# A change to a kernel

A Trainium2 kernel in raw Bass. Each change is traced through the code before it is run; then its result is given, and at the end why.

## The inputs

From the reference program:

~~~python
kernel_name = 'mk_adaln_ffn_d2_seqx_r8_70a462'
~~~

The reference program's inputs, by name, type and shape:

~~~text
x: float32 [128, 32, 256]
itok_B_1_198: int32 [128]
itok_Bx257_0_4111: int32 [128, 257]
itok_B_37_3939: int32 [128]
L0_cond_weights: float32 [200, 32, 32]
L0_ffn_gate_weight: float32 [8, 256]
L0_ffn_gate_lora_A: float32 [16, 256]
L0_ffn_gate_lora_B: float32 [8, 16]
L0_ffn_gate_up_proj: float32 [8, 256, 256]
L0_ffn_down_proj: float32 [8, 128, 256]
L0_ffn_gup_lora_A: float32 [8, 16, 256]
L0_ffn_gup_lora_B: float32 [8, 256, 16]
L0_ffn_down_lora_A: float32 [8, 16, 128]
L0_ffn_down_lora_B: float32 [8, 256, 16]
L1_cond_Wq: float32 [256, 256]
L1_cond_Wk: float32 [128, 256]
L1_cond_Wv: float32 [128, 256]
L1_cond_Wo: float32 [256, 256]
L1_cond_q_norm_scale: float32 [32]
L1_cond_k_norm_scale: float32 [32]
L1_cond_k_blocks: float32 [4112, 4, 16, 32]
L1_cond_v_blocks: float32 [4112, 4, 16, 32]
L1_ffn_w_router: float32 [2, 256]
L1_ffn_w_fc: float32 [2, 1024, 256]
L1_ffn_w_proj: float32 [2, 256, 1024]
~~~

## The kernel

This version passes the check below. Parts that the changes do not touch are left out, as marked.

~~~python
from contextlib import ExitStack
import numpy as np
import concourse.bass as bass
from concourse import mybir
from concourse.alu_op_type import AluOpType as ALU
F32 = mybir.dt.float32
I32 = mybir.dt.int32
ACT = mybir.ActivationFunctionType
AX = mybir.AxisListType
P = 128
B, T, D = 128, 32, 256
NT = B * T // P
BT = P // T
NX = 5
E0, I0, R0 = 8, 128, 16
E1, H1 = 2, 1024
N0 = (2 * B * T + E0 * (P - 1)) // P + 1
N1 = (B * T + E1 * (P - 1)) // P
H, G, HD = 8, 4, 32
KW = G * HD
BLK, NBLK, NPHYS = 16, 257, 4112
WIN = 128
NR = 11
NE = 3
QR = 4
KR = (WIN + T + QR - 1) // QR + 1
NK = QR * KR
OFF = WIN + QR - 2
KP = 64 + KR
RING = 8
KV_LAG = 10
NG = B // 8
NH = H + G
RW = D + 2
QK = NH * HD
SCALE = 256.0 ** -0.5
EPS = 1e-6
BIG = 65536.0
TWO_PI = 2 * np.pi
# ... lines 40 to 42 left out
def constants():
    at, cols, n = {}, [], 0
    p = np.arange(P)
    def put(name, a):
        nonlocal n
        a = np.broadcast_to(np.asarray(a, np.float32), (P, np.shape(a)[-1]))
        at[name] = (n, n + a.shape[1])
        cols.append(a)
        n += a.shape[1]
# ... lines 52 to 64 left out
    put("quad", np.tile(np.arange(QR), NR)[None, :])
# ... lines 66 to 73 left out
    def __init__(self, eng, sem):
        self.eng, self.sem, self.base, self.n = eng, sem, 0, 0
    def mark(self, ins):
        self.n += 1
        ins.then_inc(self.sem, 1)
    def join(self):
        self.eng.wait_ge(self.sem, self.base + self.n)
    def link(self, ins):
        self.mark(ins)
        self.join()
    def enter(self, k, per_round):
        self.start = self.base + self.n
        self.base, self.n, self.per_round = self.start + k * per_round, 0, per_round
    def leave(self, rounds):
        assert self.n == self.per_round, (self.n, self.per_round)
        self.base, self.n = self.start + rounds * self.per_round, 0
class Step:
    def __init__(self, s, r, q, n, unroll, full):
        self.s, self.r, self.q, self.n, self.unroll, self.full = s, r, q, n, unroll, full
    def has(self, off):
        return self.full or 0 <= self.s + off < self.n
    def slot(self, off=0):
        return (self.q + off) % self.unroll
    def turn(self, off=0):
        return self.r + (self.q + off) // self.unroll
def skewed(eng, n, unroll, lead, lag, chain=None, per_round=0):
    rounds = (n - lead - lag) // unroll
    for s in range(-lead, lag):
        yield Step(s, s // unroll, s % unroll, n, unroll, False)
    with eng.Fori(0, rounds) as k:
        if chain:
            chain.enter(k, per_round)
        for u in range(lag, lag + unroll):
            yield Step(k * unroll + u, k + u // unroll, u % unroll, n, unroll, True)
        if chain:
            chain.leave(rounds)
    for s in range(lag + rounds * unroll, n + lag):
        yield Step(s, s // unroll, s % unroll, n, unroll, False)
def unrolled(n, unroll, lead, lag):
    for s in range(-lead, n + lag):
        yield Step(s, s // unroll, s % unroll, n, unroll, False)
def wait(eng, sem, value):
    if isinstance(value, int):
        if value <= 0:
            return
    else:
        assert value.min_val >= 1, value.min_val
    eng.wait_ge(sem, value)
def col(ap, i, n=1):
    return ap[:, bass.ds(i, n)]
def build(nc, at, x, kv_lens, table, cond, consts, cond_w, gate_t, gate_a, gate_bt, gup, down, gup_a, gup_bt,
          down_a, down_bt, wqkv, wo, norm_scale, cache, router1, fc, proj, out):
    with ExitStack() as ctx:
        def sb(name, shape, dt=F32):
            return ctx.enter_context(nc.sbuf_tensor(name, shape, dt))
        def dram(name, shape, dt=F32):
            return nc.dram_tensor(name, shape, dt, kind="Internal").ap()
        def sem(name):
            return ctx.enter_context(nc.semaphore(name))
        def sems(name, n):
            return [sem(f"{name}{i}") for i in range(n)]
        bank = [ctx.enter_context(nc.psum_tensor(f"bank{i}", [P, 512], F32)) for i in range(8)]
# ... lines 136 to 142 left out
        rows = sb("rows", [P, NT * RW])
        fill1 = sb("fill1", [P, RW])
        qt = sb("qt", [P, NT * 2 * P])
        experts = sb("experts", [P, 8192])
        kvring = sb("kvring", [P, 8192])
# ... lines 148 to 171 left out
        slot_i = sb("slot_i", [P, 3 * NT], I32)
# ... lines 173 to 176 left out
        def c(name):
            a, b = at[name]
            return cst[:, a:b]
        ident = c("ident")
# ... lines 181 to 189 left out
        s_diag, s_er, s_cmp, s_cnt, s_turn, s_turned, s_idx = (sem(n) for n in (
            "diag_ready", "entry_rows_ready", "entry_compare_ready", "later_writers_counted", "turn_ready",
            "turned", "indices_ready"))
# ... lines 193 to 212 left out
        s_oh, s_rank, s_slot, s_m, s_me = (sem(n) for n in (
            "onehot_ready", "ranks_ready", "slots_ready", "margin_ready", "margin_exp_ready"))
# ... lines 215 to 237 left out
            "combined", "turned", "turned_copied", "projected", "squared", "v_copied", "mean_square", "root",
            "normed", "roped", "q_turned", "q_turned_copied"))
        pbank = [bank[2], bank[3], bank[6], bank[7]]
        kv = [kvring[:, k * 1024:k * 1024 + 1024] for k in range(RING)]
        sc = [work[:, 5456 + k * 2 * NK:5456 + (k + 1) * 2 * NK] for k in range(4)]
        pr = [work[:, 6768 + k * 2 * NK:6768 + (k + 1) * 2 * NK] for k in range(4)]
        mn, sm, ri = ([work[:, 8080 + k * 8 + j * 4:8084 + k * 8 + j * 4] for j in range(2)] for k in range(3))
        pn = [work[:, k * 1024:k * 1024 + 1024] for k in range(4)]
        pen = [work[:, 4096 + k * 168:4096 + k * 168 + NK] for k in range(4)]
        kt = [work[:, 4800 + k * 2 * NK:4800 + (k + 1) * 2 * NK] for k in range(2)]
        pt = [work[0:KP, 8192 + k * 512:8704 + k * 512] for k in range(4)]
        ot = [route[:, 1280 + k * 256:1536 + k * 256] for k in range(2)]
        qb = [cosine[:, k * 256:k * 256 + 256] for k in range(2)]
        junk = [sine[:, k * 256:k * 256 + 256] for k in range(2)]
        wdiff = wr1[:, 0:D]
        kbank, sbank, tbank, rbank, vbank = bank[0], bank[1:3], bank[3:5], bank[5], bank[6:8]
        NC = B // 2
        s4_in = sems("kv_rows_in", RING)
        s4_qb = sems("att_q_in", 2)
        s4_pen = sems("att_penalty_in", 4)
        s4_rr = sem("att_ranks_read")
# ... lines 259 to 296 left out
        onehot0, onehot1 = route[:, 1024:1280], route[:, 1024:1024 + 2 * E1]
        def stage3_drained(eng):
            eng.wait_ge(s3_tq, NT)
            for k in range(4):
                eng.wait_ge(s3_st[k], 16 * NT // 4)
                eng.wait_ge(s3_sc[k], 16 * NT // 4)
# ... lines 303 to 318 left out
            def store_y(g):
                sp.wait_ge(s1_yc, BT * g + BT)
                sp.dma_start(y_dram.rearrange("(i p) d -> p i d", p=P)[:, BT * g:BT * g + BT, :],
                             rows[:, BT * g * RW:(BT * g + BT) * RW].rearrange("p (i d) -> p i d", d=RW)[:, :, 0:D]).then_inc(s_yst, 16)
# ... lines 323 to 361 left out
            def fc_weights(tile):
                expert = nc.s_assert_within(sp.value_load(te1[0:1, tile:tile + 1]), 0, E1 - 1,
                                            skip_runtime_bounds_check_because="tile experts are clamped")
                wait(sp, s6_f, 2 * tile - 2)
                sp.dma_start(fc_s[tile % 2], fc[:, bass.ds(expert * 2048, 2048)]).then_inc(s6_fc[tile % 2], 16)
# ... lines 367 to 380 left out
        def _(pool):
            def gather(dst, src, index, done, bound=None):
                kw = {} if bound is None else {"bounds_check": bound, "oob_is_err": False}
                pool.indirect_dma_start(dst, None, src, bass.IndirectOffsetOnAxis(ap=index, axis=0), **kw).then_inc(done, 16)
            def scatter(dst, src, index, done, bound=None):
                kw = {} if bound is None else {"bounds_check": bound, "oob_is_err": False}
                pool.indirect_dma_start(dst, bass.IndirectOffsetOnAxis(ap=index, axis=0), src, None, **kw).then_inc(done, 16)
            pool.wait_ge(s_cond, 16)
            gather(cw_buffer, cond_w.rearrange("s c d -> s (c d)"), cond_i[:, 0:1], s_cwg)
            def stage_blocks(k):
                gather(block_buffer, cache_blocks, entry_i[:, k:k + 1], s_stg)
            def copy_blocks(k):
                pool.wait_ge(s_stg, 16 * (k + 1))
                pool.dma_start(copies_blocks[k], block_buffer).then_inc(s_stw, 16)
# ... lines 395 to 419 left out
            pool.wait_ge(s_stw, 16 * NE)
            def cached(i):
                wait(pool, s4_pv, 2 * (i - RING + 1))
                gather(kv[i % RING], cache_quads, read_i[:, i:i + 1], s4_in[i % RING], NPHYS * BLK // QR - 1)
            def written(i):
                pool.wait_ge(s4_in[i % RING], 32 * (i // RING) + 16)
                gather(kv[i % RING], copies_quads, read_i[:, B // 2 + i:B // 2 + i + 1], s4_in[i % RING], NE * B * BLK // QR - 1)
            for k in range(4):
                pool.wait_ge(s2_out[k], 16 * ((N0 + 3 - k) // 4))
            for i in range(NT + KV_LAG):
                if i < NT:
                    wait(pool, s3_c, i - 3)
                    for j in range(2):
                        gather(og[i % 4][j], slots0_out, slot_i[:, j * NT + i:j * NT + i + 1], s3_og[i % 4])
                t = i - KV_LAG
                if t >= 0:
                    if t == 0:
                        pool.wait_ge(s_idx, 1)
                    pool.wait_ge(s3_qk, t + 1)
                    pool.wait_ge(s3_v, t + 1)
                    scatter(copies, qkv[t % 4][:, 2 * P:512], dest_i[:, t:t + 1], s3_sc[t % 4],
                            NE * B * BLK - 1)
            for k in range(4):
                pool.wait_ge(s3_sc[k], 16 * NT // 4)
            for i in range(RING):
                cached(i)
            pool.wait_ge(s_zw1, 16)
            def scatter_tile(i):
                pool.wait_ge(s_slot, i // 2 + 2)
                pool.wait_ge(s4_wc, i + 1)
                scatter(slots1, rows[:, i * RW:i * RW + RW], slot_i[:, 2 * NT + i:2 * NT + i + 1], s_sc1)
            stage3_drained(pool)
            pool.wait_ge(s3_tqc, NT)
            for i in range(RING):
                written(i)
            for s in range(4, NC + 12):
                if s + 4 < NC:
                    cached(s + 4)
                if RING <= s + 3 < NC:
                    pool.wait_ge(s4_kt, s + 2)
                    written(s + 3)
                if s >= 14 and s % 4 in (2, 3):
                    wait(pool, s4_s, min(s + 2, NC))
                    scatter_tile(2 * ((s - 14) // 4) + s % 4 - 2)
            for k in range(4):
                pool.wait_ge(s3_st[k], 16 * NT // 4)
            token = lambda i: meta[i % 4][:, 0:1].bitcast(I32)
            for i in range(-2, N1):
                m = i + 2
                if m < N1:
                    pool.wait_ge(s6_in[m % 4], 16 * (m // 4) + 16)
                    wait(pool, s6_e, m - 3)
                    wait(pool, s6_st[m % 2], 16 * (m // 2 - 1))
                    pool.tensor_copy(meta[m % 4].bitcast(I32), ys[m % 4][:, D:RW].bitcast(I32)).then_inc(s6_m, 1)
                if 0 <= i + 1 < N1:
                    pool.wait_ge(s6_m, i + 2)
# ... lines 476 to 481 left out
        def _(act):
            ch = Chain(act, s_ac)
            for st in unrolled(NT, 4, 2, 1):
                if st.has(2):
                    tile = st.s + 2
                    act.wait_ge(s1_y, tile + 1)
                    act.activation(col(rows, tile * RW, D), bank[tile % 2][:, 0:D], ACT.Copy).then_inc(s1_yc, 1)
                if st.has(0):
                    act.wait_ge(s1_yt, st.s + 1)
                    wait(act, s1_lt, st.s // BT - 1)
                    act.activation(yt[st.s // BT % 2].rearrange("p (h i c) -> p h i c", h=2, i=BT)[:, :, st.q, :],
                                   bank[2 + st.s % 2][:, 0:D].rearrange("p (h c) -> p h c", h=2), ACT.Copy).then_inc(s1_ytc, 1)
                if st.s == 1:
                    act.dma_start(lora_gup_a, gup_a).then_inc(s_lora, 16)
# ... lines 496 to 527 left out
            for st in skewed(act, NT, 4, 2, 6):
                if st.has(1):
                    q = st.slot(1) % 2
                    act.wait_ge(s3_t, st.s + 2)
                    wait(act, s3_q, st.s)
                    act.activation(x1t[q], bank[q][:, 0:D], ACT.Copy).then_inc(s3_tc, 1)
                if st.has(-1):
                    q = st.slot(-1)
# ... lines 536 to 538 left out
                if st.has(-5):
                    act.wait_ge(s3_tq, st.s - 4)
                    act.activation(col(qt, (st.s - 5) * 2 * P, 2 * P).rearrange("p (b h t) -> p h b t", b=BT, h=2),
                                   bank[4 + st.slot(-5) % 2][:, 0:2 * P].rearrange("p (h b t) -> p h b t", h=2, b=BT),
                                   ACT.Copy, scale=-SCALE).then_inc(s3_tqc, 1)
                if st.has(-2):
                    q = st.slot(-2)
                    act.wait_ge(s3_q, st.s - 1)
                    wait(act, s3_sc[q], 16 * st.turn(-2))
                    act.activation(qkv[q][:, QK:512], pbank[q][:, QK:512], ACT.Copy).then_inc(s3_v, 1)
                    act.wait_ge(s3_ms, st.s - 1)
                    wait(act, s3_xn, st.s - 3)
                    act.activation(sd[q % 2], ms[q % 2], ACT.Sqrt, bias=c("eps"), scale=1.0 / HD).then_inc(s3_sd, 1)
            stage3_drained(act)
            def exponentials(st, q):
                k = 2 * (st.slot() % 2) + q
                act.wait_ge(s4_ttr, 4 * st.s + 2 * q + 2)
                if q == 0:
                    wait(act, s4_pn, st.s - 1)
                for g in range(2):
                    act.activation(pr[k][:, g * NK:g * NK + NK], sc[k][:, g * NK:g * NK + NK], ACT.Exp,
                                   bias=mn[k // 2][:, 2 * q + g:2 * q + g + 1], scale=-1.0,
                                   accum_out=sm[k // 2][:, 2 * q + g:2 * q + g + 1]).then_inc(s4_ex, 1)
            for st in skewed(act, NC, 8, 1, 8):
                if st.q % 2 == 1 and st.has(-5):
                    tile, t = 4 * st.turn(-5) + st.slot(-5) // 2, st.slot(-5) // 2 % 2
                    act.wait_ge(s4_pv, BT * (tile + 1))
                    act.activation(ot[t], vbank[t][:, 0:D], ACT.Copy).then_inc(s4_oc, 1)
                if st.has(0):
                    exponentials(st, 0)
                if st.has(-2):
                    wait(act, s4_pv, 2 * st.s - 6)
                    for q in range(2):
                        act.wait_ge(s4_tp, 2 * st.s - 3 + q)
                        act.activation(pt[2 * (st.slot(-2) % 2) + q], tbank[q][0:KP, :], ACT.Copy).then_inc(s4_tpc, 1)
                if st.has(0):
                    exponentials(st, 1)
                if st.q % 2 == 0 and st.has(-6):
                    tile, t = 4 * st.turn(-6) + st.slot(-6) // 2, st.slot(-6) // 2 % 2
                    act.wait_ge(s4_w, tile + 1)
                    act.activation(col(rows, tile * RW, D), vbank[t][:, D:2 * D], ACT.Copy).then_inc(s4_wc, 1)
            for st in skewed(act, 2 * N1, 8, 3, 2):
                if st.q % 2 == 1 and st.has(3):
                    tile, tile_slot, t = 4 * st.turn(3) + st.slot(3) // 2, st.slot(3) // 2, st.slot(3) // 2 % 2
                    act.wait_ge(s6_t, tile + 1)
                    wait(act, s6_f, 2 * tile - 2)
                    act.activation(yst[t], bank[7 * t][:, 0:D], ACT.Copy).then_inc(s6_tc, 1)
                    act.wait_ge(s6_m, tile + 1)
                    wait(act, s6_w, tile - 1)
                    act.activation(ew[t], meta[tile_slot][:, 1:2], ACT.Exp).then_inc(s6_e, 1)
                if st.has(2):
                    h = st.s + 2
                    act.wait_ge(s6_f, h + 1)
                    wait(act, s6_l, h - 1)
                    act.activation(half[st.slot(2) % 2], bank[1 + st.slot(2) % 2][:, :], ACT.Copy, scale=0.5).then_inc(s6_h, 1)
                    act.wait_ge(s6_l, h + 1)
                    wait(act, s6_p, h - 1)
                    act.activation(av[st.slot(2) % 2], lk[st.slot(2) % 2], ACT.Square).then_inc(s6_a, 1)
        @block.tensor
        def _(pe):
# ... lines 599 to 604 left out
            pe.wait_ge(s_diag, 1)
            pe.matmul(bank[6][:, :], c("ones"), diag, start=True, stop=True).then_inc(s_er, 1)
            pe.wait_ge(s1_bd, 16 * BT)
            pe.wait_ge(s_gatec, 1)
# ... lines 609 to 637 left out
            def fold(e):
                wait(pe, s_foldc, 2 * (e - 1))
                for h in range(2):
                    pe.matmul(bank[e % 2][:, h * 256:h * 256 + 256], lora_gup_a[:, e * D + h * P:e * D + h * P + P],
                              lora_gup_b[:, e * 256:e * 256 + 256], start=True, stop=True)
                pe.matmul(bank[2 + e % 2][:, 0:D], lora_down_a[:, e * I0:e * I0 + I0],
                          lora_down_b[:, e * D:e * D + D], start=True, stop=True).then_inc(s_fold, 1)
# ... lines 645 to 670 left out
            def turn_indices():
                pe.wait_ge(s_turn, 1)
                pe.wait_ge(s2_tac, N0)
                pe.transpose(bank[4][:, P:2 * P], dest_b, ident)
                for w in range(2):
                    pe.matmul(bank[4][:, 2 * P + w * B // 2:2 * P + (w + 1) * B // 2], in_pair[w], c("couple"), start=True, stop=True)
                pe.matmul(bank[4][:, 3 * P:4 * P], c("ones"), offset_diag, start=True, stop=True).then_inc(s_turned, 1)
                pe.wait_ge(s_idx, 1)
            pe.wait_ge(s_te0, 1)
            pe.wait_ge(s_folded, 2 * E0)
            def expert_of(te, tile, n):
                v = pe.value_load(te[0:1, bass.ds(tile, 1)])
                return nc.s_assert_within(v, 0, n - 1, skip_runtime_bounds_check_because="tile experts are clamped")
# ... lines 684 to 740 left out
            pe.wait_ge(s3_tqc, NT)
            def group_ranks(g):
                pe.wait_ge(s_oh, g + 2)
                wait(pe, s4_rr, g)
                pe.matmul(rbank[:, 0:2 * E1], c("before"), onehot1, start=True, stop=False)
                pe.matmul(rbank[:, E1:2 * E1], c("ones"), onehot1[:, 0:E1], start=False, stop=True)
                for i in range(2):
                    mm = pe.matmul(rbank[:, 16:16 + E1], c("ones"), onehot1[:, i * E1:i * E1 + E1],
                                   start=(i == 0), stop=(i == 1))
                mm.then_inc(s_rank, 1)
            for st in skewed(pe, NC, 8, 1, 13):
                if st.has(1):
                    q = st.slot(1)
                    pe.wait_ge(s4_in[q], 32 * st.turn(1) + 32)
                    wait(pe, s4_ktc, st.s + 1)
                    for r in range(QR):
                        mm = pe.transpose(kbank[:, r * KP:r * KP + KP], kv[q][0:KP, r * 256:r * 256 + KW], ident[0:KP, 0:KP])
                    mm.then_inc(s4_kt, 1)
                if st.q % 4 == 0 and st.has(-12):
                    group_ranks(2 * st.turn(-12) + st.slot(-12) // 4)
                if st.q % 2 == 0 and st.has(-6):
                    tile, t = 4 * st.turn(-6) + st.slot(-6) // 2, st.slot(-6) // 2 % 2
                    pe.wait_ge(s4_oc, tile + 1)
                    for h in range(2):
                        mm = pe.matmul(vbank[t][:, D:2 * D], ot[t][:, h * P:h * P + P], wo_sb[:, h * D:h * D + D],
                                       start=(h == 0), stop=(h == 1))
                    mm.then_inc(s4_w, 1)
                if st.has(-2):
                    pe.wait_ge(s4_pn, st.s - 1)
                    if st.has(-3):
                        wait(pe, s4_pv, 2 * st.s - 6)
                    if st.has(-3) and st.slot(-3) % 2 == 0:
                        wait(pe, s4_wc, 4 * st.turn(-3) + st.slot(-3) // 2 - 1)
                    for q in range(2):
                        wait(pe, s4_tpc, 2 * st.s - 5 + q)
                        for r in range(QR):
                            mm = pe.transpose(tbank[q][0:KP, r * P:r * P + P],
                                              pn[st.slot(-2) % 4][:, q * 512 + r * P:q * 512 + r * P + KP], ident)
                        mm.then_inc(s4_tp, 1)
                def values(st, q):
                    n, x = st.slot(-3), st.slot(-3) % 2
                    t = n // 2 % 2
                    for r in range(QR):
                        for g in range(2):
                            for j in range(2):
                                p0, k0 = HD * (2 * ((q + j) % 2) + g), 64 * j
                                mm = pe.matmul(vbank[t][p0:p0 + HD, 0:D].rearrange("p (h b t) -> p b h t", h=2, b=BT)[:, 2 * x + j, :, :],
                                               kv[n][k0:k0 + KR, r * 256 + KW + p0:r * 256 + KW + p0 + HD],
                                               pt[2 * x + q][k0:k0 + KR, r * P + 64 * g:r * P + 64 * g + 64], start=(r == 0), stop=(r == QR - 1))
                    mm.then_inc(s4_pv, 1)
                if st.has(-3):
                    if not st.has(-2):
                        pe.wait_ge(s4_tpc, 2 * st.s - 4)
                        pe.wait_ge(s4_pv, 2 * st.s - 6)
                    values(st, 0)
                if st.has(1):
                    n, x = st.slot(1), st.slot(1) % 2
                    t = n // 2 % 2
                    pe.wait_ge(s4_ktc, st.s + 2)
                    if x == 0:
                        pe.wait_ge(s4_qb[t], 16 * (2 * st.turn(1) + n // 4) + 16)
                    wait(pe, s4_ttr, 4 * (st.s + 1))
                    for q in range(2):
                        if q == 1 and st.has(-3):
                            pe.wait_ge(s4_pv, 2 * st.s - 5)
                        for g in range(G):
                            p0 = HD * g
                            mm = pe.matmul(sbank[g // 2][64 * (g % 2):64 * (g % 2) + 64, q * NK:q * NK + NK],
                                           qb[t][p0:p0 + HD, (2 * x + q) * 64:(2 * x + q) * 64 + 64],
                                           kt[x][p0:p0 + HD, q * NK:q * NK + NK], start=True, stop=True)
                    mm.then_inc(s4_s, 1)
                if st.has(-3):
                    if not st.has(1):
                        pe.wait_ge(s4_pv, 2 * st.s - 5)
                    values(st, 1)
            pe.wait_ge(s_exp1, 16)
            pe.wait_ge(s_slot, NG + 2)
            for st in unrolled(2 * N1, 8, 4, 4):
                if st.has(2):
# ... lines 820 to 849 left out
        def _(dve):
# ... lines 851 to 885 left out
            def logit_rows(g):
                dve.wait_ge(s1_lt, g + 1)
                wait(dve, s1_lg, g - 1)
                dve.tensor_copy(lt[g % 2], bank[4][0:E0, :]).then_inc(s1_ltc, 1)
            def logits(g):
                dve.wait_ge(s1_lg, g + 1)
                dve.tensor_copy(logit0[:, g * BT * E0:(g + 1) * BT * E0], bank[5][:, 0:BT * E0]).then_inc(s1_lgc, 1)
            def by_expert(ap, n):
                return ap.rearrange("p (i e) -> p i e", e=n)
            buf = [route[:, 256 * k:256 * k + 256] for k in range(9)]
            b_eq, b_first, b_rest, b_second, _, b_incl, b_slot, b_prod, b_small = buf
            def best(logits, onehot, top, a, b):
                n = b - a
                by = lambda ap: by_expert(ap[:, a * E0:b * E0], E0)
                rev = c("rev8")[:, None, :].broadcast_to([P, n, E0])
                spread_top = lambda ap: ap[:, a:b, None].broadcast_to([P, n, E0])
                link(dve.tensor_reduce(top[:, a:b], by(logits), AX.X, ALU.max))
                link(dve.tensor_tensor(by(b_eq), by(logits), spread_top(top), ALU.is_equal))
                link(dve.tensor_tensor(by(b_eq), by(b_eq), rev, ALU.mult))
                link(dve.tensor_reduce(b_small[:, 96 + a:96 + b], by(b_eq), AX.X, ALU.max))
                link(dve.tensor_tensor(by(onehot), rev, spread_top(b_small[:, 96:128]), ALU.is_equal))
            def top_two(a, b):
                dve.wait_ge(s1_lgc, b // BT)
                part = lambda ap: ap[:, a * E0:b * E0]
                best(logit0[:], b_first, b_small[:, 0:32], a, b)
                link(dve.scalar_tensor_tensor(out=part(b_rest), in0=part(b_first), scalar=-1e30, in1=part(logit0[:]),
                                              op0=ALU.mult, op1=ALU.add))
                best(b_rest, b_second, b_small[:, 32:64], a, b)
                return dve.tensor_tensor(part(onehot0), part(b_first), part(b_second), ALU.add)
# ... lines 915 to 917 left out
            def match_blocks(a, b):
                for k in range(a, b):
                    ins = dve.scalar_tensor_tensor(out=match[:, k * NE * B:(k + 1) * NE * B], in0=entry_rows,
                                                   scalar=blocks[:, k:k + 1], in1=c("entry"), op0=ALU.is_equal, op1=ALU.mult)
                link(ins)
            def owners(a, b):
                link(dve.tensor_reduce(owner[:, a:b], match[:, a * NE * B:b * NE * B].rearrange("p (k e) -> p k e", k=b - a),
                                       AX.X, ALU.max))
# ... lines 926 to 1022 left out
            def wrapped(a, part):
                if part in (0, 2):
                    bound, step, op = (float(np.pi), -TWO_PI, ALU.is_gt) if part == 0 else (float(-np.pi), TWO_PI, ALU.is_lt)
                    return dve.tensor_scalar(turns, a[:], bound, step, op, ALU.mult)
                if part in (1, 3):
                    return dve.tensor_tensor(a[:], a[:], turns, ALU.add)
                return dve.tensor_scalar(a[:], a[:], 3.1415925, -3.1415925, ALU.min, ALU.max)
# ... lines 1030 to 1134 left out
            for st in skewed(dve, NT, 4, 3, 7, ch, 16):
# ... lines 1136 to 1158 left out
                if st.has(3):
                    wait(dve, s3_t, st.s)
                    wait(dve, s3_st[qc], 16 * st.turn(3))
                    dve.scalar_tensor_tensor(out=x1s[qc], in0=og[qc][1], scalar=col(weight, tile + NT), in1=x1a,
                                             op0=ALU.mult, op1=ALU.add).then_inc(s3_c, 1)
                if st.has(-3):
# ... lines 1165 to 1171 left out
                    wait(dve, s3_tq, st.s - 6)
                    wait(dve, s3_sc[q4], 16 * st.turn(-3))
                    lo, hi = (lambda ap: ap.rearrange("p (h w f) -> p h w f", h=NH, w=2)[:, :, 0, :],
                              lambda ap: ap.rearrange("p (h w f) -> p h w f", h=NH, w=2)[:, :, 1, :])
# ... lines 1176 to 1181 left out
            margins = b_small[:, 0:NT]
            link(dve.tensor_tensor(wdiff, wr1[:, D:2 * D], wr1[:, 0:D], ALU.subtract))
            link(dve.memset(counts, 0.0))
            for st in skewed(dve, NC, 8, 1, 14, ch, 4 + 2 * 4):
                x = st.q % 2
                if st.has(0):
                    dve.wait_ge(s4_s, st.s + 1)
                    wait(dve, s4_ex, 4 * (st.s - 1))
                    for q in range(2):
# ... lines 1191 to 1193 left out
                        for g in range(2):
                            dve.tensor_tensor_reduce(sc[k][:, g * NK:g * NK + NK], sbank[g][:, q * NK:q * NK + NK], pen[k],
                                                     1.0, 3e38, ALU.add, ALU.min, mn[x][:, 2 * q + g:2 * q + g + 1]).then_inc(s4_ttr, 1)
                if st.has(1):
                    dve.wait_ge(s4_kt, st.s + 2)
                    for j in range(2):
                        ins = dve.tensor_copy(kt[st.slot(1) % 2][:, j * NK:j * NK + NK].rearrange("p (q r) -> p r q", r=QR),
                                              kbank[:, 0:QR * KP].rearrange("p (r x) -> p r x", r=QR)[:, :, 64 * j:64 * j + KR])
                    ins.then_inc(s4_ktc, 1)
                if st.q % 4 == 1 and st.has(-13):
                    g = 2 * st.turn(-13) + st.slot(-13) // 4
                    dve.wait_ge(s_rank, g + 2)
                    ranks1 = by_expert(rbank[:, 0:2 * E1], E1)
                    link(dve.tensor_tensor(by_expert(placed, E1), ranks1, counts[:, None, :].broadcast_to([P, 2, E1]), ALU.add))
                    dve.tensor_tensor(counts, counts, rbank[:, 16:16 + E1], ALU.add).then_inc(s4_rr, 1)
                    link(dve.tensor_tensor(placed, placed, onehot1, ALU.mult))
                    at0, at1 = by_expert(placed, E1)[:, :, 0], by_expert(placed, E1)[:, :, 1]
                    link(dve.scalar_tensor_tensor(out=where, in0=by_expert(onehot1, E1)[:, :, 1], scalar=float(N1 * P - 1),
                                                  in1=at0, op0=ALU.mult, op1=ALU.add))
                    link(dve.tensor_tensor(where, where, at1, ALU.subtract))
                    dve.tensor_copy(col(slot_i, 2 * NT + g * 2, 2), where).then_inc(s_slot, 1)
                if st.q % 2 == 0 and st.has(-8):
                    tile, t = 4 * st.turn(-8) + st.slot(-8) // 2, st.slot(-8) // 2 % 2
                    dve.wait_ge(s4_wc, tile + 1)
                    ch.mark(dve.scalar_tensor_tensor(out=junk[t], in0=col(rows, tile * RW, D), scalar=1.0, in1=wdiff,
                                                     op0=ALU.mult, op1=ALU.mult, accum_out=col(margins, tile)))
                if st.q % 4 == 3 and st.has(-11):
                    g = 2 * st.turn(-11) + st.slot(-11) // 4
                    oh1 = by_expert(onehot1, E1)
                    margin = col(margins, g * 2, 2)
                    ch.join()
                    dve.scalar_tensor_tensor(out=by_expert(col(rows, g * 2 * RW, 2 * RW), RW)[:, :, D + 1], in0=margin,
                                             scalar=-1.0, in1=margin, op0=ALU.mult, op1=ALU.min)
                    dve.tensor_scalar(oh1[:, :, 0], margin, 0.0, None, ALU.is_le)
                    dve.tensor_scalar(oh1[:, :, 1], margin, 0.0, None, ALU.is_gt).then_inc(s_oh, 1)
                if st.has(-1):
                    n, y = st.slot(-1), st.slot(-1) % 2
                    dve.wait_ge(s4_ex, 4 * st.s)
                    dve.reciprocal(ri[y], sm[y]).then_inc(s4_ri, 1)
                    wait(dve, s4_tp, 2 * st.s - 8)
                    dve.wait_ge(s4_ri, st.s)
                    for q in range(2):
                        for g in range(2):
                            ins = dve.tensor_scalar(
                                pn[n % 4][:, (g + q) % 2 * 512:(g + q) % 2 * 512 + 512].rearrange("p (r x) -> p r x", r=QR)[:, :, 64 * q:64 * q + KR],
                                pr[2 * y + q][:, g * NK:g * NK + NK].rearrange("p (q r) -> p r q", r=QR),
                                ri[y][:, 2 * q + g:2 * q + g + 1], None, ALU.mult)
                    ins.then_inc(s4_pn, 1)
            dve.wait_ge(s_slot, NG + 1)
            link(dve.tensor_scalar(b_small[:, 56:57], counts[:, 0:1], 1.0 / P, None, ALU.mult))
            dve.tensor_scalar(te1[:], c("tileno"), b_small[:, 56:57], None, ALU.is_ge).then_inc(s_slot, 1)
            for st in skewed(dve, 2 * N1, 4, 3, 4, ch, 2):
                if st.has(2):
# ... lines 1247 to 1263 left out
def kernel(**inputs):
# ... lines 1265 to 1267 left out
    def halves(w):
        return w.reshape(-1, P, w.shape[-1]).transpose(1, 0, 2).reshape(P, -1)
# ... lines 1270 to 1301 left out
    args = [nc.dram_tensor(f"in_{k}", v.shape, mybir.dt.from_np(v.dtype), kind="ExternalInput").ap()
            for k, v in arrays.items()]
    out = nc.dram_tensor("out_x", (B * T, D), F32, kind="ExternalOutput").ap()
# ... lines 1305 to 1307 left out
def norm_rows(q_scale, k_scale):
    row = np.concatenate([np.tile(q_scale, H), np.tile(k_scale, G)])
    return np.broadcast_to(row[None, :], (P, QK))
~~~

## The check

Each version is built for the chip and then run in the instruction-level simulator with its race detector on. The run must end, and the outputs must be finite and agree with the reference within bounds. A version can fail by a data race, a semaphore race, a deadlock, NaN or inf, wrong values, a read of memory that it has not written, or a refusal by the build. The simulator fills memory that was never written with NaN and refuses most reads of bytes that still belong to an earlier tile. The race detector takes semaphore waits and drains, with what follows from them, as order. Queue order serves between TensorE's matmuls and transposes, except in the row-tile case below; on another engine it does not order a compute instruction's write after an earlier compute instruction's read, whatever the distance. It also counts as data races, when nothing orders them, two engines on one PSUM bank and 32-partition quadrant, reads included; two matmuls from different row tiles of one tiling mode into one bank and quadrant; and two Pool instructions in which different Q7 cores both read or both write the same 16 partitions, the cores being counted from each operand's start partition. A wait on an engine's compute instruction covers its earlier compute instructions. Most reads of SBUF or PSUM bytes last written under another tensor's name are refused, padding included.

## Change 1, to the kernel above

~~~diff
--- before.py
+++ after.py
@@ -27,7 +27,7 @@
 NK = QR * KR
 OFF = WIN + QR - 2
 KP = 64 + KR
-RING = 8
+RING = 12
 KV_LAG = 10
 NG = B // 8
 NH = H + G
@@ -238,7 +238,7 @@
             "combined", "turned", "turned_copied", "projected", "squared", "v_copied", "mean_square", "root",
             "normed", "roped", "q_turned", "q_turned_copied"))
         pbank = [bank[2], bank[3], bank[6], bank[7]]
-        kv = [kvring[:, k * 1024:k * 1024 + 1024] for k in range(RING)]
+        kv = [kvring[:, k * 1024:k * 1024 + 1024] for k in range(8)] + [experts[:, k * 1024:k * 1024 + 1024] for k in range(4)]
         sc = [work[:, 5456 + k * 2 * NK:5456 + (k + 1) * 2 * NK] for k in range(4)]
         pr = [work[:, 6768 + k * 2 * NK:6768 + (k + 1) * 2 * NK] for k in range(4)]
         mn, sm, ri = ([work[:, 8080 + k * 8 + j * 4:8084 + k * 8 + j * 4] for j in range(2)] for k in range(3))
@@ -431,6 +431,10 @@
                     wait(pool, s3_c, i - 3)
                     for j in range(2):
                         gather(og[i % 4][j], slots0_out, slot_i[:, j * NT + i:j * NT + i + 1], s3_og[i % 4])
+                if i == 4:
+                    pool.wait_ge(s_idx, 1)
+                if i >= 4 and i % 2 == 0 and i // 2 - 2 < RING:
+                    cached(i // 2 - 2)
                 t = i - KV_LAG
                 if t >= 0:
                     if t == 0:
@@ -441,8 +445,6 @@
                             NE * B * BLK - 1)
             for k in range(4):
                 pool.wait_ge(s3_sc[k], 16 * NT // 4)
-            for i in range(RING):
-                cached(i)
             pool.wait_ge(s_zw1, 16)
             def scatter_tile(i):
                 pool.wait_ge(s_slot, i // 2 + 2)
@@ -452,15 +454,15 @@
             pool.wait_ge(s3_tqc, NT)
             for i in range(RING):
                 written(i)
-            for s in range(4, NC + 12):
-                if s + 4 < NC:
-                    cached(s + 4)
-                if RING <= s + 3 < NC:
+            for s in range(4, NC + 11):
+                if s - 4 + RING < NC:
+                    cached(s - 4 + RING)
+                if RING <= s - 5 + RING < NC:
                     pool.wait_ge(s4_kt, s + 2)
-                    written(s + 3)
-                if s >= 14 and s % 4 in (2, 3):
-                    wait(pool, s4_s, min(s + 2, NC))
-                    scatter_tile(2 * ((s - 14) // 4) + s % 4 - 2)
+                    written(s - 5 + RING)
+                if s >= 13 and s % 4 in (1, 2):
+                    wait(pool, s4_s, min(s + 1, NC))
+                    scatter_tile(2 * ((s - 13) // 4) + s % 4 - 1)
             for k in range(4):
                 pool.wait_ge(s3_st[k], 16 * NT // 4)
             token = lambda i: meta[i % 4][:, 0:1].bitcast(I32)
@@ -559,24 +561,25 @@
                     act.activation(pr[k][:, g * NK:g * NK + NK], sc[k][:, g * NK:g * NK + NK], ACT.Exp,
                                    bias=mn[k // 2][:, 2 * q + g:2 * q + g + 1], scale=-1.0,
                                    accum_out=sm[k // 2][:, 2 * q + g:2 * q + g + 1]).then_inc(s4_ex, 1)
-            for st in skewed(act, NC, 8, 1, 8):
+            for st in skewed(act, NC, 8, 1, 9):
                 if st.q % 2 == 1 and st.has(-5):
                     tile, t = 4 * st.turn(-5) + st.slot(-5) // 2, st.slot(-5) // 2 % 2
                     act.wait_ge(s4_pv, BT * (tile + 1))
                     act.activation(ot[t], vbank[t][:, 0:D], ACT.Copy).then_inc(s4_oc, 1)
-                if st.has(0):
-                    exponentials(st, 0)
-                if st.has(-2):
-                    wait(act, s4_pv, 2 * st.s - 6)
-                    for q in range(2):
-                        act.wait_ge(s4_tp, 2 * st.s - 3 + q)
-                        act.activation(pt[2 * (st.slot(-2) % 2) + q], tbank[q][0:KP, :], ACT.Copy).then_inc(s4_tpc, 1)
-                if st.has(0):
-                    exponentials(st, 1)
                 if st.q % 2 == 0 and st.has(-6):
                     tile, t = 4 * st.turn(-6) + st.slot(-6) // 2, st.slot(-6) // 2 % 2
                     act.wait_ge(s4_w, tile + 1)
                     act.activation(col(rows, tile * RW, D), vbank[t][:, D:2 * D], ACT.Copy).then_inc(s4_wc, 1)
+                if st.has(0):
+                    exponentials(st, 0)
+                if st.has(-2):
+                    x = st.slot(-2) % 2
+                    wait(act, s4_pv, 2 * st.s - 6)
+                    for n, q in enumerate((x, 1 - x)):
+                        act.wait_ge(s4_tp, 2 * st.s - 3 + n)
+                        act.activation(pt[2 * x + q], tbank[q][0:KP, :], ACT.Copy).then_inc(s4_tpc, 1)
+                if st.has(0):
+                    exponentials(st, 1)
             for st in skewed(act, 2 * N1, 8, 3, 2):
                 if st.q % 2 == 1 and st.has(3):
                     tile, tile_slot, t = 4 * st.turn(3) + st.slot(3) // 2, st.slot(3) // 2, st.slot(3) // 2 % 2
@@ -748,71 +751,74 @@
                     mm = pe.matmul(rbank[:, 16:16 + E1], c("ones"), onehot1[:, i * E1:i * E1 + E1],
                                    start=(i == 0), stop=(i == 1))
                 mm.then_inc(s_rank, 1)
-            for st in skewed(pe, NC, 8, 1, 13):
-                if st.has(1):
-                    q = st.slot(1)
-                    pe.wait_ge(s4_in[q], 32 * st.turn(1) + 32)
-                    wait(pe, s4_ktc, st.s + 1)
+            def values(st, second):
+                n, x = st.slot(-3), st.slot(-3) % 2
+                q, t = (1 - x if second else x), n // 2 % 2
+                for r in range(QR):
+                    for g in range(2):
+                        for j in range(2):
+                            p0, k0 = HD * (2 * ((q + j) % 2) + g), 64 * j
+                            mm = pe.matmul(vbank[t][p0:p0 + HD, 0:D].rearrange("p (h b t) -> p b h t", h=2, b=BT)[:, 2 * x + j, :, :],
+                                           kv[n][k0:k0 + KR, r * 256 + KW + p0:r * 256 + KW + p0 + HD],
+                                           pt[2 * x + q][k0:k0 + KR, r * P + 64 * g:r * P + 64 * g + 64], start=(r == 0), stop=(r == QR - 1))
+                mm.then_inc(s4_pv, 1)
+            for st in skewed(pe, NC, 12, 2, 12):
+                if st.has(-3):
+                    if not st.has(0):
+                        pe.wait_ge(s4_tpc, 2 * st.s - 5)
+                    if not st.has(0) and st.slot(-3) % 2 == 0:
+                        pe.wait_ge(s4_wc, (st.s - 3) // 2 - 1)
+                    values(st, False)
+                if st.has(2):
+                    q = st.slot(2)
+                    pe.wait_ge(s4_in[q], 32 * st.turn(2) + 32)
+                    wait(pe, s4_ktc, st.s + 2)
                     for r in range(QR):
                         mm = pe.transpose(kbank[:, r * KP:r * KP + KP], kv[q][0:KP, r * 256:r * 256 + KW], ident[0:KP, 0:KP])
                     mm.then_inc(s4_kt, 1)
-                if st.q % 4 == 0 and st.has(-12):
-                    group_ranks(2 * st.turn(-12) + st.slot(-12) // 4)
-                if st.q % 2 == 0 and st.has(-6):
-                    tile, t = 4 * st.turn(-6) + st.slot(-6) // 2, st.slot(-6) // 2 % 2
+                if st.q % 4 == 3 and st.has(-11):
+                    group_ranks(3 * st.turn(-11) + st.slot(-11) // 4)
+                if st.has(-2):
+                    x = st.slot(-2) % 2
+                    pe.wait_ge(s4_pn, st.s - 1)
+                    for n, q in enumerate((x, 1 - x)):
+                        wait(pe, s4_tpc, 2 * st.s - (4 if n == 0 else 5))
+                        if n == 1 and st.has(-3):
+                            pe.wait_ge(s4_pv, 2 * st.s - 5)
+                        for r in range(QR):
+                            mm = pe.transpose(tbank[q][0:KP, r * P:r * P + P],
+                                              pn[st.slot(-2) % 4][:, q * 512 + r * P:q * 512 + r * P + KP], ident)
+                        mm.then_inc(s4_tp, 1)
+                if st.q % 2 == 1 and st.has(-5):
+                    tile, t = 6 * st.turn(-5) + st.slot(-5) // 2, st.slot(-5) // 2 % 2
                     pe.wait_ge(s4_oc, tile + 1)
                     for h in range(2):
                         mm = pe.matmul(vbank[t][:, D:2 * D], ot[t][:, h * P:h * P + P], wo_sb[:, h * D:h * D + D],
                                        start=(h == 0), stop=(h == 1))
                     mm.then_inc(s4_w, 1)
-                if st.has(-2):
-                    pe.wait_ge(s4_pn, st.s - 1)
-                    if st.has(-3):
-                        wait(pe, s4_pv, 2 * st.s - 6)
-                    if st.has(-3) and st.slot(-3) % 2 == 0:
-                        wait(pe, s4_wc, 4 * st.turn(-3) + st.slot(-3) // 2 - 1)
-                    for q in range(2):
-                        wait(pe, s4_tpc, 2 * st.s - 5 + q)
-                        for r in range(QR):
-                            mm = pe.transpose(tbank[q][0:KP, r * P:r * P + P],
-                                              pn[st.slot(-2) % 4][:, q * 512 + r * P:q * 512 + r * P + KP], ident)
-                        mm.then_inc(s4_tp, 1)
-                def values(st, q):
-                    n, x = st.slot(-3), st.slot(-3) % 2
-                    t = n // 2 % 2
-                    for r in range(QR):
-                        for g in range(2):
-                            for j in range(2):
-                                p0, k0 = HD * (2 * ((q + j) % 2) + g), 64 * j
-                                mm = pe.matmul(vbank[t][p0:p0 + HD, 0:D].rearrange("p (h b t) -> p b h t", h=2, b=BT)[:, 2 * x + j, :, :],
-                                               kv[n][k0:k0 + KR, r * 256 + KW + p0:r * 256 + KW + p0 + HD],
-                                               pt[2 * x + q][k0:k0 + KR, r * P + 64 * g:r * P + 64 * g + 64], start=(r == 0), stop=(r == QR - 1))
-                    mm.then_inc(s4_pv, 1)
                 if st.has(-3):
                     if not st.has(-2):
                         pe.wait_ge(s4_tpc, 2 * st.s - 4)
-                        pe.wait_ge(s4_pv, 2 * st.s - 6)
-                    values(st, 0)
+                        pe.wait_ge(s4_pv, 2 * st.s - 5)
+                    values(st, True)
                 if st.has(1):
                     n, x = st.slot(1), st.slot(1) % 2
                     t = n // 2 % 2
                     pe.wait_ge(s4_ktc, st.s + 2)
                     if x == 0:
-                        pe.wait_ge(s4_qb[t], 16 * (2 * st.turn(1) + n // 4) + 16)
+                        pe.wait_ge(s4_qb[t], 16 * (3 * st.turn(1) + n // 4) + 16)
                     wait(pe, s4_ttr, 4 * (st.s + 1))
                     for q in range(2):
-                        if q == 1 and st.has(-3):
-                            pe.wait_ge(s4_pv, 2 * st.s - 5)
+                        if q == 1 and st.has(-2):
+                            pe.wait_ge(s4_tpc, 2 * st.s - 3)
+                            if st.slot(-2) % 2 == 0:
+                                wait(pe, s4_wc, 6 * st.turn(-2) + st.slot(-2) // 2 - 1)
                         for g in range(G):
                             p0 = HD * g
                             mm = pe.matmul(sbank[g // 2][64 * (g % 2):64 * (g % 2) + 64, q * NK:q * NK + NK],
                                            qb[t][p0:p0 + HD, (2 * x + q) * 64:(2 * x + q) * 64 + 64],
                                            kt[x][p0:p0 + HD, q * NK:q * NK + NK], start=True, stop=True)
                     mm.then_inc(s4_s, 1)
-                if st.has(-3):
-                    if not st.has(1):
-                        pe.wait_ge(s4_pv, 2 * st.s - 5)
-                    values(st, 1)
             pe.wait_ge(s_exp1, 16)
             pe.wait_ge(s_slot, NG + 2)
             for st in unrolled(2 * N1, 8, 4, 4):
@@ -1182,7 +1188,7 @@
             margins = b_small[:, 0:NT]
             link(dve.tensor_tensor(wdiff, wr1[:, D:2 * D], wr1[:, 0:D], ALU.subtract))
             link(dve.memset(counts, 0.0))
-            for st in skewed(dve, NC, 8, 1, 14, ch, 4 + 2 * 4):
+            for st in skewed(dve, NC, 8, 2, 13, ch, 4 + 2 * 4):
                 x = st.q % 2
                 if st.has(0):
                     dve.wait_ge(s4_s, st.s + 1)
@@ -1194,38 +1200,6 @@
                         for g in range(2):
                             dve.tensor_tensor_reduce(sc[k][:, g * NK:g * NK + NK], sbank[g][:, q * NK:q * NK + NK], pen[k],
                                                      1.0, 3e38, ALU.add, ALU.min, mn[x][:, 2 * q + g:2 * q + g + 1]).then_inc(s4_ttr, 1)
-                if st.has(1):
-                    dve.wait_ge(s4_kt, st.s + 2)
-                    for j in range(2):
-                        ins = dve.tensor_copy(kt[st.slot(1) % 2][:, j * NK:j * NK + NK].rearrange("p (q r) -> p r q", r=QR),
-                                              kbank[:, 0:QR * KP].rearrange("p (r x) -> p r x", r=QR)[:, :, 64 * j:64 * j + KR])
-                    ins.then_inc(s4_ktc, 1)
-                if st.q % 4 == 1 and st.has(-13):
-                    g = 2 * st.turn(-13) + st.slot(-13) // 4
-                    dve.wait_ge(s_rank, g + 2)
-                    ranks1 = by_expert(rbank[:, 0:2 * E1], E1)
-                    link(dve.tensor_tensor(by_expert(placed, E1), ranks1, counts[:, None, :].broadcast_to([P, 2, E1]), ALU.add))
-                    dve.tensor_tensor(counts, counts, rbank[:, 16:16 + E1], ALU.add).then_inc(s4_rr, 1)
-                    link(dve.tensor_tensor(placed, placed, onehot1, ALU.mult))
-                    at0, at1 = by_expert(placed, E1)[:, :, 0], by_expert(placed, E1)[:, :, 1]
-                    link(dve.scalar_tensor_tensor(out=where, in0=by_expert(onehot1, E1)[:, :, 1], scalar=float(N1 * P - 1),
-                                                  in1=at0, op0=ALU.mult, op1=ALU.add))
-                    link(dve.tensor_tensor(where, where, at1, ALU.subtract))
-                    dve.tensor_copy(col(slot_i, 2 * NT + g * 2, 2), where).then_inc(s_slot, 1)
-                if st.q % 2 == 0 and st.has(-8):
-                    tile, t = 4 * st.turn(-8) + st.slot(-8) // 2, st.slot(-8) // 2 % 2
-                    dve.wait_ge(s4_wc, tile + 1)
-                    ch.mark(dve.scalar_tensor_tensor(out=junk[t], in0=col(rows, tile * RW, D), scalar=1.0, in1=wdiff,
-                                                     op0=ALU.mult, op1=ALU.mult, accum_out=col(margins, tile)))
-                if st.q % 4 == 3 and st.has(-11):
-                    g = 2 * st.turn(-11) + st.slot(-11) // 4
-                    oh1 = by_expert(onehot1, E1)
-                    margin = col(margins, g * 2, 2)
-                    ch.join()
-                    dve.scalar_tensor_tensor(out=by_expert(col(rows, g * 2 * RW, 2 * RW), RW)[:, :, D + 1], in0=margin,
-                                             scalar=-1.0, in1=margin, op0=ALU.mult, op1=ALU.min)
-                    dve.tensor_scalar(oh1[:, :, 0], margin, 0.0, None, ALU.is_le)
-                    dve.tensor_scalar(oh1[:, :, 1], margin, 0.0, None, ALU.is_gt).then_inc(s_oh, 1)
                 if st.has(-1):
                     n, y = st.slot(-1), st.slot(-1) % 2
                     dve.wait_ge(s4_ex, 4 * st.s)
@@ -1239,6 +1213,38 @@
                                 pr[2 * y + q][:, g * NK:g * NK + NK].rearrange("p (q r) -> p r q", r=QR),
                                 ri[y][:, 2 * q + g:2 * q + g + 1], None, ALU.mult)
                     ins.then_inc(s4_pn, 1)
+                if st.has(2):
+                    dve.wait_ge(s4_kt, st.s + 3)
+                    for j in range(2):
+                        ins = dve.tensor_copy(kt[st.slot(2) % 2][:, j * NK:j * NK + NK].rearrange("p (q r) -> p r q", r=QR),
+                                              kbank[:, 0:QR * KP].rearrange("p (r x) -> p r x", r=QR)[:, :, 64 * j:64 * j + KR])
+                    ins.then_inc(s4_ktc, 1)
+                if st.q % 4 == 0 and st.has(-12):
+                    g = 2 * st.turn(-12) + st.slot(-12) // 4
+                    dve.wait_ge(s_rank, g + 2)
+                    ranks1 = by_expert(rbank[:, 0:2 * E1], E1)
+                    link(dve.tensor_tensor(by_expert(placed, E1), ranks1, counts[:, None, :].broadcast_to([P, 2, E1]), ALU.add))
+                    dve.tensor_tensor(counts, counts, rbank[:, 16:16 + E1], ALU.add).then_inc(s4_rr, 1)
+                    link(dve.tensor_tensor(placed, placed, onehot1, ALU.mult))
+                    at0, at1 = by_expert(placed, E1)[:, :, 0], by_expert(placed, E1)[:, :, 1]
+                    link(dve.scalar_tensor_tensor(out=where, in0=by_expert(onehot1, E1)[:, :, 1], scalar=float(N1 * P - 1),
+                                                  in1=at0, op0=ALU.mult, op1=ALU.add))
+                    link(dve.tensor_tensor(where, where, at1, ALU.subtract))
+                    dve.tensor_copy(col(slot_i, 2 * NT + g * 2, 2), where).then_inc(s_slot, 1)
+                if st.q % 2 == 1 and st.has(-7):
+                    tile, t = 4 * st.turn(-7) + st.slot(-7) // 2, st.slot(-7) // 2 % 2
+                    dve.wait_ge(s4_wc, tile + 1)
+                    ch.mark(dve.scalar_tensor_tensor(out=junk[t], in0=col(rows, tile * RW, D), scalar=1.0, in1=wdiff,
+                                                     op0=ALU.mult, op1=ALU.mult, accum_out=col(margins, tile)))
+                if st.q % 4 == 2 and st.has(-10):
+                    g = 2 * st.turn(-10) + st.slot(-10) // 4
+                    oh1 = by_expert(onehot1, E1)
+                    margin = col(margins, g * 2, 2)
+                    ch.join()
+                    dve.scalar_tensor_tensor(out=by_expert(col(rows, g * 2 * RW, 2 * RW), RW)[:, :, D + 1], in0=margin,
+                                             scalar=-1.0, in1=margin, op0=ALU.mult, op1=ALU.min)
+                    dve.tensor_scalar(oh1[:, :, 0], margin, 0.0, None, ALU.is_le)
+                    dve.tensor_scalar(oh1[:, :, 1], margin, 0.0, None, ALU.is_gt).then_inc(s_oh, 1)
             dve.wait_ge(s_slot, NG + 1)
             link(dve.tensor_scalar(b_small[:, 56:57], counts[:, 0:1], 1.0 / P, None, ALU.mult))
             dve.tensor_scalar(te1[:], c("tileno"), b_small[:, 56:57], None, ALU.is_ge).then_inc(s_slot, 1)
~~~

### Trace

1. Hunks in order.
- `RING` 8→12: length of `sems("kv_rows_in", RING)`, pool loops, modulus in `cached`/`written`.
- `kv`: slots 8..11 become `experts[:, 0:4096]`.
- Pool stage 3: `s_idx` wait at i=4; `cached(0..11)` at i=4,6,..,26.
- Pool: the block of `cached` calls after the `s3_sc` waits goes.
- Pool stage 4: new offsets, scatter moved a step earlier.
- ACT: lag 9, `s4_wc` copy moved up, `pt` copies in order (x, 1-x).
- PE: unroll 12, lead 2, reordered transposes, values and waits.
- DVE: lead 2, lag 13, `kt` copy last and one item earlier, three blocks moved.

2. Ring counts. NC=64, KR=41, NK=164, KP=105. `cached(i)` waits `s4_pv` ≥ 2*(i-11). Slot i%12 was last read by item i-12, whose two value halves bring `s4_pv` to 2*(i-12)+2 = 2*(i-11). Equal. `written(i)` waits 32*(i//12)+16, the cached gather of that round; PE waits 32*turn+32. One DMA per semaphore is in flight at a time, so no shared-increment ambiguity arises.

3. Pool loop, `range(4, 75)`. `cached(s+8)` runs for s=4..55, items 12..63. `written(s+7)` runs for s=5..56, items 12..63; 0..11 are written before. At s=4 `cached(12)` waits `s4_pv` ≥ 2, reached at PE step 3, which needs kv items up to 5. At s=30 `cached(38)` waits 54 (item 26, PE step 29), needing kv item 31, already issued. No cycle. Scatter: s=13 gives tile 0, 14 gives 1, 17 gives 2, 73 gives 30, 74 gives 31. All 32 are issued once.

4. Early `cached` in stage 3. Does it read indices before they exist? `if i == 4: pool.wait_ge(s_idx, 1)` precedes the first call, and the index matmuls for `dest_b` and `in_pair` share one `s_turned`. The DVE lines raising `s_idx` are left out. PE itself waits `s_idx` in `turn_indices`, whose `bank[4]` serves stage 3's `s3_tq` too, so the result is expected before stage 3 and the wait at i=4 should not block. The source is the cache; the stage 3 scatter writes `copies`, so no DRAM overlap appears.

5. Who else uses those bytes? Stage 2's reads of `experts` precede the `s2_out` waits, which stand before this pool loop, if `experts` holds the stage 2 weights. A stage 3 alias in `experts` or `kvring` sits in omitted lines; that is not guessed at. The old prefetch preceded `stage3_drained(pool)`, so `kvring` could not be an unguarded x1 store buffer. Could `fc_weights` overwrite slots 8..11 too soon? `te1` is computed after `s_slot` NG+1, hence after all `s4_wc`, `s4_w`, `s4_oc` and all 128 `s4_pv`. A load depending on `te1` follows every kv read.

6. PE trips: rounds = (64-14)//12 = 4; prologue s=-2..11, loop 12..59, tail 60..75. In the loop s-11 ≥ 1 and s+2 ≤ 61, so `full` is sound. `6*turn(-5)+slot(-5)//2` is (s-5)/2; s=5 gives 0, s=67 gives 31. `3*turn(-11)+slot(-11)//4` gives g=0 at 11, 15 at 71. The `qb` count 3*turn+n//4 is tile//2. Twelve is divisible by 4 and by 2*2, so `pn`, `pt` and bank parity hold.

7. Row tiles in `values`: q=0 sends row tile 0 to quadrants 0,1 and row tile 64 to quadrants 2,3; q=1 swaps them. Unordered swaps would be a race. Item x=0 goes q=0,1; x=1 goes q=1,0. So from one item's second half to the next item's first half the mapping is unchanged and queue order serves. Within an item the swap needs `s4_pv` ≥ 2(s-3)+1 = 2s-5: the n==1 branch waits exactly that, and without `has(-2)` the fallback does.

8. `pt` readiness. First half at step s needs `s4_tpc` ≥ 2s-5. The previous step's `pe.wait_ge(s4_tpc, 2 * st.s - 3)` gives 2(s-1)-3 = 2s-5. It exists for previous steps up to 62, so values to s=63; from s=64 `not st.has(0)` supplies 2s-5. Second half needs 2s-4, waited at n==0 or in the fallback. `pt` reuse: ACT waits `s4_pv` ≥ 2s-6, item s-4 done.

9. `vbank` reuse. Tile T's first values at s=2T+3 must follow ACT's read of tile T-2, `s4_wc` ≥ T-1. The previous step waits (s'-2)/2-1 = T-1; at s=65 the fallback waits 62//2-1 = 30 = T-1 for T=31. Loop minimum at u=12 is 4, so `wait`'s assertion holds. The output matmul at s=2tile+5 meets values of the next tile, in the other bank, and follows `s4_oc`. The interleaved accumulation groups in `values` occupy different quadrants, which the Trainium skill's PSUM page treats as independent.

10. `tbank`: item s-2 first uses `tbank[x]`, the second bank of item s-3, released at `s4_tpc` 2s-4; then `tbank[1-x]`, released at 2s-5. Both waits match. ACT's `s4_tp` waits 2s-3+n follow the same order.

11. `kbank` and `kt`. PE transposes item s+2 after `s4_ktc` ≥ s+2. DVE step s waits `s4_kt` ≥ s+3 and writes `kt[s%2]`, last read by item s's scores; `s4_s` ≥ s+1 was waited at the step's start. Scores of s+1 wait `s4_ktc` ≥ s+2. Closed.

12. Does the new wait at PE's q==1 deadlock? It wants ACT step s's first `tpc`. ACT there needs `ttr` 4s+2 (scores issued at PE step s-1), `pn` s-1 (DVE step s-1), `s4_pv` 2s-6 (PE step s-1) and `tp` 2s-3, issued earlier in PE step s. ACT's moved `s4_wc` copy at 2tile+6 needs `s4_w` from PE step 2tile+5. All are earlier work. Progress holds.

13. ACT rounds = 54//8 = 6, loop 9..56, tail to 72; last `s4_wc` at s=68. DVE rounds = 49//8 = 6, loop 13..60 (60+2=62), tail to 76; last rank at 72. Per round: two ranks of four links plus four marks = 12, equal to 4+2*4.

14. DVE group order: marks of tiles 2g, 2g+1 at 4g+7 and 4g+9, one-hot at 4g+10 after `ch.join()`, PE ranks at 4g+11, DVE ranks at 4g+12. One-hot g+1 at 4g+14 overwrites `onehot1` after `s_rank` covered PE's read and after a join on a mark at 4g+13, later than the ranks' reads. `junk[t]` repeats only across a join. `rbank` is released by `s4_rr` ≥ g.

15. Refusals: all operands keep shapes and engines; `experts` slots are SBUF under one name. SBUF does not grow. Four more semaphores are taken; the total is not printed in full. Rows 41..63 of the new slots may keep stale `experts` bytes if indices are out of bounds there; the `kt` copy takes 0:41 and 64:105 only, and values read only those rows.

16. Weighing: every printed count matches, and no fault was found. The riskiest new access is the early gather into `experts` and `kvring`, ordered in print by the `s2_out` and `s_idx` waits, with aliases in omitted lines as the residue. The row-tile swap is closed by `pe.wait_ge(s4_pv, 2 * st.s - 5)`. The forecast is a pass.

Verdict before the run: it passes the check (chance of passing: 77 in 100).

### Result

The version passed the check. It also gave the right result on a Trainium2 chip.

## Why change 1 passed

A near version failed with a data race:

~~~text
PsumBankConflict: PSUM bank conflict (core 0): PE WRITE(bank4) and the earlier Activation READ(bank4) both use PSUM bank 4, partitions 0-31, and nothing orders them: the earlier instruction is Activation instruction #407 and engine PE is only synchronized with Activation instructions through #406.
Prior Instruction I-4498 : ACT Activation wait:S[att_probs_turned]>=2 out=[dt.float32@work_set+8704:[[10240, 105], [1, 512]]] in=[dt.float32@bank4_set:[[512, 105], [1, 512]], 0, 1, 0] func=ActivationFunctionType.Copy  update:S[att_probs_turned_copied]++1
[cut]
~~~

From that version to this one:

~~~diff
--- before.py
+++ after.py
@@ -783,5 +783,5 @@
                     pe.wait_ge(s4_pn, st.s - 1)
                     for n, q in enumerate((x, 1 - x)):
-                        wait(pe, s4_tpc, 2 * st.s - (5 if x == q else 4) + 0)
+                        wait(pe, s4_tpc, 2 * st.s - (4 if n == 0 else 5))
                         if n == 1 and st.has(-3):
                             pe.wait_ge(s4_pv, 2 * st.s - 5)
~~~

The easiest place to break was the reversed transpose order into two `tbank` banks. ACT copies item i as `tbank[x]` then `tbank[1-x]`, raising `s4_tpc` to 2i+1 and 2i+2. PE step s transposes item s-2. Its parity is opposite to that of item s-3, so its first bank is the one copied last: it needs 2(s-3)+2 = 2s-4, and the second bank needs 2s-5. `wait(pe, s4_tpc, 2 * st.s - (4 if n == 0 else 5))` gives exactly these.

The near version's `5 if x == q else 4` swaps them, because x == q is n == 0. The named ACT instruction waits `>=2` and copies bank 4, which is `tbank[1]`, to work+8704, which is `pt[1]`: item 0, second copy, bringing `s4_tpc` to 2. PE step 3 then transposes item 1 into `tbank[1]` after waiting only for 1. That matches PE being synchronized through #406 while the reader is #407; the PE instruction itself is cut, so its identity is likely.

The rule, from the message and the PSUM page, is that two engines may not be unordered on one bank and quadrant, reads included. The wait value comes from the code.

The trace in hindsight. The forecast was right. Step 10 decided it: it gives 2s-4 for the first bank and 2s-5 for the second, the very values the near version swaps. Recounted at s=3: 2 and 1, in agreement with the message.

One detail of step 1 is false: the DVE `kt` copy is not last in its step. The diff puts it after the `pn` writes and before the rank, margin and one-hot blocks. No later step rests on that, and no other false step was found.

Steps 4 and 5 rested on left-out lines: where DVE raises `s_idx`, the stage 2 use of `experts`, and possible stage 3 aliases. Step 15 left the semaphore total open. The pass settles these for the simulator run: the early gathers neither hung nor raced, and the build accepted the semaphores. The separate chip run gave the right result.

To carry over. When alternate items visit two PSUM banks in opposite orders, recount each refill wait from the previous item's release order: the first bank refilled is the last one released and needs the larger semaphore value.
